# A change to a kernel

A Trainium2 kernel in raw Bass. Each change is traced through the code before it is run; then its result is given, and at the end why.

## The inputs

From the reference program:

~~~python
kernel_name = 'mk_recurrent_d2_jaxref_r8_5c15aa'
~~~

The reference program's inputs, by name, type and shape:

~~~text
L0_attn_hidden_states: float32 [8, 256, 256]
L0_attn_qkv_w: float32 [6144, 256]
L0_attn_out_w: float32 [256, 2048]
L0_attn_gate_w: float32 [2048, 256]
L0_attn_norm_w: float32 [2048]
L0_ffn_weight: int8 [256, 256]
L0_ffn_w_scale: float32 [256, 1]
L0_ffn_bias: float32 [256]
L1_attn_Wq: float32 [256, 256]
L1_attn_bq: float32 [256]
L1_attn_Wk: float32 [256, 256]
L1_attn_bk: float32 [256]
L1_attn_Wv: float32 [256, 256]
L1_attn_bv: float32 [256]
L1_attn_Wo: float32 [256, 256]
L1_attn_bo: float32 [256]
L1_ffn_expert_bias: float32 [8]
L1_ffn_gate_w: float32 [8, 256]
L1_ffn_w1: float32 [8, 128, 256]
L1_ffn_w2: float32 [8, 256, 128]
L1_ffn_w3: float32 [8, 128, 256]
L1_ffn_sw1: float32 [128, 256]
L1_ffn_sw2: float32 [256, 128]
L1_ffn_sw3: float32 [128, 256]
~~~

## The kernel

This version passes the check below. Parts that the changes do not touch are left out, as marked.

~~~python
from contextlib import ExitStack
import concourse.bass as bass
from concourse import mybir
ALU = mybir.AluOpType
ACT = mybir.ActivationFunctionType
AX = mybir.AxisListType
F32 = mybir.dt.float32
F32R = mybir.dt.float32r
F16 = mybir.dt.float16
BF16 = mybir.dt.bfloat16
I8 = mybir.dt.int8
I32 = mybir.dt.int32
U32 = mybir.dt.uint32
P = 128
BATCHES, SEQ, HID = 8, 256, 256
TOK = BATCHES * SEQ
TILES = TOK // P
CH = HID // P
HEADS0, D0 = 32, 64
PAIRS = HEADS0 // 2
GROUP = 512
GROUPS = TOK // GROUP
# ... lines 23 to 25 left out
STEPS = PAIRS * GROUPS
# ... lines 27 to 33 left out
BT = SEQ // P
UNITS = BT * (EX // EG)
QKVR = 3 * HID + EXPERTS
def wait(eng, sem, value):
    if isinstance(value, int) and value <= 0:
        return
    eng.wait_ge(sem, value)
def slopes():
# ... lines 42 to 47 stand in the diff
        def ksb(name, shape, dt):
            return keep.enter_context(nc.sbuf_tensor(name, shape, dt))
        bank = [keep.enter_context(nc.psum_tensor("bank0", [P, 512], F32))]
# ... lines 51 to 59 left out
        identb = ksb("identb", [P, P], BF16)
        ones = ksb("ones", [P, 1], F32)
# ... lines 62 to 69 left out
        with ExitStack() as layer0:
            def sb(name, shape, dt):
                return layer0.enter_context(nc.sbuf_tensor(name, shape, dt))
            ssq = sb("ssq", [P, TOK], F32)
# ... lines 74 to 76 left out
            mv = sb("mv", [P, TILES, 2], F32)
            rstd = sb("rstd", [P, TILES], F32)
            wb = sb("wb", [P, CH, HID], BF16)
            w_sc = sb("w_sc", [P, HID], F32)
            bias = sb("bias", [P, HID], F32)
# ... lines 82 to 100 left out
def normalise(nc, bank, x, ident, identb, ones, xn_hi, xn_lo, decay, ssq, acc, mv, rstd, wb, w_sc, bias,
              stage, w0_in, w_hi, w_lo, w_hi_done, w_split, v_split, q_proj, k_proj, half, x_last_in, wqkv, wqkv_in,
              cleared, rows_d, x_d, w0_d, ffn_w_d, ffn_sc_d, ffn_b_d, wqkv1_d):
    with ExitStack() as ctx:
        def sb(name, shape, dt):
            return ctx.enter_context(nc.sbuf_tensor(name, shape, dt))
        def sem(name):
            return ctx.enter_context(nc.semaphore(name))
# ... lines 109 to 132 left out
        NG = TILES // 4
# ... lines 134 to 136 left out
        def _(sp):
# ... lines 138 to 149 left out
        def _(pool):
# ... lines 151 to 163 left out
            for g in range(NG - 1):
# ... lines 165 to 167 left out
                if g < 2:
# ... lines 169 to 171 left out
                    pool.affine_select(out=decay[:, heads, 0:P], in_=decay[:, heads, 0:P], compare_op=ALU.is_ge,
                                       fill=0.0, base=0, pattern=[[0, HEADS0 // NG], [1, P]],
# ... lines 174 to 187 left out
        def _(dve):
            def moments(g):
                dve.wait_ge(x_in[g], 16)
                for t in range(4 * g, 4 * g + 4):
                    dve.bn_stats(stats[:, t, :], x[:, t, :]).then_inc(stats_done, 1)
                for t in range(4 * g, 4 * g + 4):
                    dve.wait_ge(stats_done, t + 1)
                    dve.bn_aggr(mv[:, t, :], stats[:, t, :]).then_inc(mv_done, 1)
                dve.wait_ge(mv_done, 4 * g + 4)
                s = slice(4 * g, 4 * g + 4)
                dve.tensor_scalar(var[:, s], mv[:, s, 1], 1e-5, None, ALU.add).then_inc(var_done, 1)
# ... lines 199 to 219 left out
        def _(act):
# ... lines 221 to 236 left out
        def _(pe):
# ... lines 238 to 255 left out
def linear_attention(nc, bank, ident, identb, ones, xn1, xn_hi, xn_lo, decay, acc, ssq, x, g16, mv, rstd,
                     wb, w_sc, bias, stage, w_in, w_hi, w_lo, w_hi_done, w_split, v_split, q_proj, k_proj, half,
                     x_last_in, mv1, rstd1, cleared, rows_d, w0_d):
    with ExitStack() as ctx:
        def sb(name, shape, dt):
            return ctx.enter_context(nc.sbuf_tensor(name, shape, dt))
        def sem(name):
            return ctx.enter_context(nc.semaphore(name))
# ... lines 264 to 273 left out
        th = sb("th", [P, 2, GROUP], F32)
# ... lines 275 to 282 left out
        ms_first = sb("ms_first", [P, BT], F32)
# ... lines 284 to 302 left out
        g_act = sem("g_act")
# ... lines 304 to 336 left out
        acc_done = sem("acc_done")
        block = ctx.enter_context(nc.Block())
        LINKS = 13
# ... lines 340 to 345 stand in the diff
            return tensor[:, 2 * b:2 * b + 2] if isinstance(b, int) else tensor[:, bass.ds(2 * b, 2)]
        @block.sync
        def _(sp):
            def load(pair, i):
                wait(sp, w_split, pair - 1)
                wait(sp, wo_ready, pair - 1)
                sp.dma_start(stage[i][:], w0_d[pair]).then_inc(w_in[i], 16)
            sp.wait_ge(cleared, 16)
# ... lines 354 to 360 left out
        def _(pool):
            def split(pair, i):
                pool.wait_ge(w_hi_done, pair + 1)
                wide = stage[i][:, 0:CH * COLS].rearrange("p (c n) -> p c n", c=CH)
                for cols, done in ((slice(2 * P, 3 * P), v_split), (slice(0, 2 * P), None),
                                   (slice(3 * P, 4 * P), w_split)):
                    part = pool.tensor_tensor(w_lo[:, i, :, cols], wide[:, :, cols],
                                              w_hi[:, i, :, cols].bitcast(F32), ALU.subtract)
                    if done is not None:
                        part.then_inc(done, 1)
# ... lines 371 to 417 left out
        def _(act):
# ... lines 419 to 422 left out
            def queries(n):
                act.wait_ge(q_proj, n + 1)
                wait(act, q_low, n)
                act.activation(q[:], bank[0][:], ACT.Silu).then_inc(q_act, 1)
                act.wait_ge(q_act, n + 1)
                wait(act, scored, 4 * n)
                act.activation(q_hi[:], q[:], ACT.Copy).then_inc(q_high, 1)
            def keys(n):
                act.wait_ge(k_proj, n + 1)
                wait(act, k_low, n)
                act.activation(k[:], bank[1][:], ACT.Silu).then_inc(k_act, 1)
                act.wait_ge(k_act, n + 1)
                act.activation(k_hi[:], k[:], ACT.Copy).then_inc(k_high, 1)
# ... lines 436 to 502 left out
        def _(dve):
            def out_weights(pair, i, turn):
                wait(dve, wo_split, pair - 1)
                dve.wait_ge(w_in[i], 16 * (turn + 1))
                dve.tensor_scalar(wo[i][:], stage[i][:, CH * COLS:CH * COLS + HID],
                                  stage[i][:, WROW - 1:WROW], 0.5, ALU.mult, ALU.mult).then_inc(wo_ready, 1)
            def decays(t, j, pair):
# ... lines 510 to 513 left out
                dve.tensor_tensor(aw[:, j, 2 * P:3 * P], bank[SCORE[j]][:, 2 * P:3 * P],
                                  decay[:, head, 0:P], ALU.mult).then_inc(decayed, 1)
            def low_queries(n):
                dve.wait_ge(q_high, n + 1)
                wait(dve, scored, 4 * n)
                dve.tensor_tensor(q_lo[:], q[:], q_hi[:].bitcast(F32), ALU.subtract).then_inc(q_low, 1)
            def low_keys(n):
                dve.wait_ge(k_high, n + 1)
                wait(dve, scored, 4 * n)
                dve.tensor_tensor(k_lo[:], k[:], k_hi[:].bitcast(F32), ALU.subtract).then_inc(k_low, 1)
            def gates(t, s):
                dve.wait_ge(squared, t + 1)
                dve.wait_ge(g_act, t + 1)
                wait(dve, gated_split, t)
                dve.scalar_tensor_tensor(gated[:], th[:, s % 2], 1.0, bank[4][:], ALU.add, ALU.mult)\
                    .then_inc(gated_done, 1)
# ... lines 530 to 538 stand in the diff
                    dve.wait_ge(int8_step, k + n)
                if s == 0:
                    dve.tensor_copy(mean_now[:], sequence(mv, b)[:, :, 0]).then_inc(int8_step, 1)
# ... lines 542 to 556 left out
                if s == 2:
# ... lines 558 to 566 left out
                    dve.tensor_scalar(q16[:], xq[:], -ROUND, None, ALU.add).then_inc(int8_step, 1)
# ... lines 568 to 582 left out
                if s == 7:
                    dve.wait_ge(z_tanh, b + 1)
                    dve.tensor_scalar(sg16, thz[:], 0.5, 0.5, ALU.mult, ALU.add).then_inc(int8_step, 1)
                    link(13)
                    dve.tensor_tensor(sequence(g16, b), z16[:], sg16, ALU.mult)
            def last_moments():
# ... lines 589 to 591 left out
                for m in range(GT):
                    dve.wait_ge(moment_step, m + 1)
                    dve.bn_aggr(mv[:, TILES - GT + m, :], stats[:, m, :]).then_inc(moment_step, 1)
# ... lines 595 to 597 left out
            def centre(s):
# ... lines 599 to 601 left out
                for m in range(GT):
                    t = 2 * EARLY + GT * s + m
                    last = dve.tensor_scalar(xn[:, m, :], x[:, t, :], mv[:, t, 0:1], rstd[:, t:t + 1],
                                             ALU.subtract, ALU.mult)
# ... lines 606 to 612 stand in the diff
                dve.wait_ge(rms_first_done, 1)
                for m in range(BT):
                    last = dve.scalar_tensor_tensor(xn[:, m, :], acc[:, m, :], rms_first[:, m:m + 1], g16[:, m, :],
                                                    ALU.mult, ALU.mult)
                last.then_inc(branch_first_done, 1)
            def first_moments():
# ... lines 619 to 625 left out
                dve.tensor_scalar(var[:, 0:BT], mv1[:, 0:BT, 1], 1e-5, None, ALU.add).then_inc(moment_step, 1)
# ... lines 627 to 631 left out
            def low_x(i):
                dve.wait_ge(x_high, i + 1)
                c = slice((EARLY + i) * SEQ, (EARLY + i + 1) * SEQ)
                dve.tensor_tensor(xn_lo[:, :, c], bank[5][:].rearrange("p (c n) -> p c n", c=CH),
                                  xn_hi[:, :, c].bitcast(F32), ALU.subtract).then_inc(x_low, 1)
# ... lines 637 to 688 left out
        def _(pe):
            def columns(n, s, what, out, done):
                i, g = s % 2, s % BODY // 2
                toks = slice(g * GROUP, (g + 1) * GROUP)
# ... lines 693 to 725 left out
            def values(n, s, it):
                for i in range(2):
# ... lines 728 to 732 left out
                    for m in range(2):
                        tile = GT * (s % BODY // 2) + 2 * i + m
                        toks = slice(tile * P, (tile + 1) * P)
# ... lines 736 to 742 left out
            def scores(t):
# ... lines 744 to 746 left out
                for b in range(2):
                    at = b * SEQ
                    for o, keys, n in ((0, at, SEQ), (SEQ, at + P, P)):
                        queries = slice(at + SEQ - n, at + SEQ)
                        for a, m in ((k_hi, q_hi), (k_hi, q_lo), (k_lo, q_hi)):
                            for h in range(2):
                                part = pe.matmul(bank[SCORE[2 * b + h]][:, o:o + n], a[rows(h), keys:keys + P],
                                                 m[rows(h), queries],
                                                 start=(a is k_hi and m is q_hi), stop=(a is k_lo))
                                if o and a is k_lo:
                                    part.then_inc(scored, 1)
            def attend(t, s):
# ... lines 759 to 763 left out
                for b in range(2):
                    for tile in range(2):
                        for h in range(2):
                            r = slice(D0 * h, D0 * (h + 1))
# ... lines 768 to 770 left out
                                             start=(tile == 0), stop=(tile == 1))
                last.then_inc(attended, 1)
# ... lines 773 to 779 stand in the diff
                pe.wait_ge(gated_done, BODY * b + 3)
                for m in range(BT):
                    for c in range(CH):
                        last = pe.transpose(bank[4][:].bitcast(BF16)[:, c * SEQ + m * P:c * SEQ + (m + 1) * P],
                                            q16[:, m, c * P:(c + 1) * P], identb[:])
                last.then_inc(q_turned, 1)
            def linear(b):
                pe.wait_ge(int8_step, LINKS * b + 10)
                pe.wait_ge(gated_done, BODY * b + 5)
                for m in range(BT):
                    for c in range(CH):
# ... lines 791 to 805 stand in the diff
                for s in range(BODY):
                    t = it * BODY + s
                    first = isinstance(it, int) and it == 0
# ... lines 809 to 811 left out
                    if not more:
                        pe.wait_ge(k_act, STEPS)
                        sum_squares(0, BT)
                    if s in (4, 6):
                        pe.wait_ge(int8_step, LINKS * it + s // 2 + 8)
# ... lines 817 to 844 left out
            with pe.Fori(1, STEPS // BODY - 1) as it:
                steps(it)
            steps(STEPS // BODY - 1, True)
            pe.wait_ge(ms_first_done, 1)
            sum_squares(BT, TILES - GT)
# ... lines 850 to 859 stand in the diff
ROUTED = 2 * TOK // P + EXPERTS
# ... lines 861 to 869 stand in the diff
    if g == TWOS - 1:
        return [g + 1, g + 2]
# ... lines 872 to 877 stand in the diff
    return g if g < TWOS or g == AT else 0 if g == TWOS else g - 1
def layer_one(nc, bank, two, x, xn, acc, g16, mv, rstd, ident, identb, ones, wqkv, wqkv_in, cleared, rows_d, parts_d,
              wo_d, bq_d, bk_d, bv_d, bo_d, ebias_d, w13_d, w2_d, out_d):
    ctx = ExitStack()
    def sb(name, shape, dt):
        return ctx.enter_context(nc.sbuf_tensor(name, shape, dt))
    def sem(name):
        return ctx.enter_context(nc.semaphore(name))
# ... lines 886 to 896 left out
    w2_hi = sb("w2_hi", [P, EX, HID], F32R)
# ... lines 898 to 906 stand in the diff
    flat = wqkv[:].rearrange("p c n -> p (c n)")
# ... lines 908 to 910 left out
    ms = sb("ms", [P, TILES], F32)
# ... lines 912 to 921 left out
    before = sb("before", [P, P], BF16)
# ... lines 923 to 968 left out
    at = sb("at", [P, 2, TILES], F32)
# ... lines 970 to 975 stand in the diff
    raw_in = [sem(f"raw_in{i}") for i in range(2)]
# ... lines 977 to 986 left out
    raw_split = sem("raw_split")
# ... lines 988 to 1004 left out
    route = sem("route")
# ... lines 1006 to 1016 left out
    oT_done = sem("oT_done")
    wo_done = sem("wo_done")
    s1_done = sem("s1_done")
    scaled = sem("scaled")
    rows_out = [sem(f"rows_out{i}") for i in range(4)]
    gx_in = [sem(f"gx_in{i}") for i in range(3)]
    x_turned = sem("x_turned")
    gx_high = sem("gx_high")
    gx_low = sem("gx_low")
# ... lines 1026 to 1045 left out
    STAGED = ("w13", 2), ("w2", 3, 9), ("w13", 0), ("w13", 1), ("w2", 0, 3)
    LINKS = 24
# ... lines 1048 to 1073 left out
    def _(sp):
        sp.dma_start(bq[:], bq_d).then_inc(w_in, 16)
        sp.dma_start(bk[:], bk_d).then_inc(w_in, 16)
        sp.dma_start(bv[:], bv_d).then_inc(w_in, 16)
        sp.dma_start(ebias[:], ebias_d).then_inc(w_in, 16)
        for i, what in enumerate(STAGED):
            wait(sp, raw_split, i - 1)
# ... lines 1081 to 1087 left out
            if i == 1:
                sp.dma_start(wo[:], wo_d.rearrange("(c p) n -> p c n", p=P)).then_inc(wo_in, 16)
                sp.dma_start(bo[:], bo_d).then_inc(wo_in, 16)
        def load_rows(j):
            if j == 0:
                sp.wait_ge(wv_split, 1)
                sp.wait_ge(wqkv_split, 1)
                for r in range(4):
                    sp.wait_ge(rows_out[r], 16 * (2 * TILES // 4))
            wait(sp, x_turned, j - 2)
            sp.dma_start(gx[:, j % 3], rows_d[2 * P * j:2 * P * j + 2 * P].rearrange("(t p) d -> p t d", p=P))\
                .then_inc(gx_in[j % 3], 16)
        def store_part(i):
            sp.wait_ge(ys_done, i + 1)
            sp.dma_start(parts_d[pair_rows(i)].rearrange("(t p) d -> p t d", p=P), ys[:, i % 3])\
                .then_inc(y_out[i % 3], 16)
        def load_shared(q):
            if q == 0:
                wait_parts_stored(sp)
            wait(sp, gy_done, q - 1)
            sp.dma_start(yg[:, q % 2, 2], parts_d.rearrange("(t p) n -> p t n", p=P)
                         [:, ROUTED + 2 * q:ROUTED + 2 * q + 2]).then_inc(shared_in[q % 2], 16)
        def store(q):
            sp.wait_ge(xo_done, q + 1)
# ... lines 1112 to 1126 left out
        for i in range(2):
            sp.wait_ge(stored[i], 16 * BATCHES // 2)
    @block.gpsimd
    def _(pool):
        def constants():
# ... lines 1132 to 1139 left out
            pool.affine_select(out=causal[:].rearrange("p (i n) -> p i n", i=2),
                               in_=causal[:].rearrange("p (i n) -> p i n", i=2), compare_op=ALU.is_ge,
                               fill=-1e30, base=0, pattern=[[0, 2], [-1, P]], channel_multiplier=1)\
# ... lines 1143 to 1152 left out
        def split_staged(i):
            pool.wait_ge(raw_high, i + 1)
            src, (hi, lo) = stage_views(i, w13_hi, w13_lo)
            n = src.shape[1]
            for e in range(n):
                last = pool.tensor_tensor(lo[:, e], src[:, e], hi[:, e].bitcast(F32), ALU.subtract)
            last.then_inc(raw_split, 1)
        def roots():
            pool.wait_ge(ms_done, 1)
            pool.tensor_tensor(rms[:], ms[:], half[:], ALU.pow).then_inc(rms_done, 1)
        def add_branch(b):
            pool.wait_ge(branch_done, b)
            pool.tensor_tensor(x[:, 2 * b:2 * b + 2], x[:, 2 * b:2 * b + 2], branch, ALU.add).then_inc(x1_done, 1)
        def power(b):
            pool.wait_ge(var_done, b)
            pool.tensor_tensor(rstd[:, 2 * b:2 * b + 2], var[:], half[:, 0:BT], ALU.pow).then_inc(rstd_done, 1)
        def centre(b):
            wait(pool, xT_done, b)
            pool.wait_ge(rstd_done, b)
            for m in range(BT):
                i = 2 * b + m
                pool.tensor_scalar(xn[:, m, :], x[:, i, :], mv[:, i, 0:1], rstd[:, i:i + 1],
                                   ALU.subtract, ALU.mult).then_inc(xn_done, 1)
        def spread_values(b):
            for t in range(BT):
                pool.wait_ge(v_read[t], b + 1)
            pool.wait_ge(w_in, 64)
            wait(pool, pv_done, b - 1)
            for t in range(BT):
                for m in range(2):
                    last = pool.tensor_tensor(
                        vm[:, b % 2, t, :, m, m * D1:(m + 1) * D1],
                        acc[:, 2 * b + t].rearrange("p (q m d) -> p q m d", m=2, d=D1)[:, :, m, :],
                        bv[:].rearrange("p (q m d) -> p q m d", m=2, d=D1)[:, :, m, :], ALU.add)
            last.then_inc(vm_done, 1)
        def spread_sums(b, f):
            pool.wait_ge(inverted, 2 * b + f + 1)
            wait(pool, rsum_turned, b)
            heads = slice(f * HH, (f + 1) * HH)
            for t in range(BT):
                wide = rinv[:, t, heads].rearrange("p (h o) -> p h o", o=1).to_broadcast([P, HH, D1])
                last = pool.tensor_tensor(rsum[:, t, heads, :], wide, one[:].to_broadcast([P, HH, D1]), ALU.mult)
            last.then_inc(rsum_done, 1)
        def send_rows(u):
# ... lines 1197 to 1210 stand in the diff
            wait(pool, gy_done, q - 1)
            for c in range(2):
                for m in range(BT):
                    pool.indirect_dma_start(yg[:, q % 2, c, m], None, parts_d,
                                            bass.IndirectOffsetOnAxis(ap=at_i[:, c, 2 * q + m:2 * q + m + 1], axis=0))\
                        .then_inc(yg_in[q % 2], 16)
        def pair_parts(q):
            pool.wait_ge(yg_in[q % 2], 64 * (q // 2 + 1))
            pool.tensor_tensor(yg[:, q % 2, 0], yg[:, q % 2, 0], yg[:, q % 2, 1], ALU.add).then_inc(y_paired, 1)
        def add(q):
            pool.wait_ge(prod_done, q + 1)
            wait(pool, stored[q % 2], 16 * (q // 2))
            pool.tensor_tensor(xo[:, q % 2], x[:, 2 * q:2 * q + 2], gy[:, q % 2].rearrange("p (t n) -> p t n", t=BT),
                               ALU.add).then_inc(xo_done, 1)
# ... lines 1225 to 1227 left out
        pool.memset(vm[:], 0.0).then_inc(tabled, 1)
        add_branch(1)
# ... lines 1230 to 1276 stand in the diff
            dve.wait_ge(consts, 8)
            dve.memset(one[:], 1.0).then_inc(biases, 1)
# ... lines 1279 to 1281 left out
            dve.tensor_scalar(par[:, 1:2], row_i[:, 1:2], 0.25, None, ALU.mult).then_inc(consts, 1)
            dve.tensor_scalar(par[:, 0:1], row_i[:, 0:1], -0.25, 0.25, ALU.mult, ALU.add).then_inc(consts, 1)
# ... lines 1284 to 1286 left out
            for m in range(2):
                dve.tensor_scalar(bqm[:, m, :], bq[:], par[:, m:m + 1], None, ALU.mult).then_inc(biases, 1)
            dve.wait_ge(biases, 3)
        def split_qkv():
            dve.wait_ge(wqkv_high, 1)
# ... lines 1292 to 1298 stand in the diff
            wait(dve, x1_done, b - 1)
            for m in range(BT):
                last = dve.scalar_tensor_tensor(branch[:, m, :], acc[:, 2 * b + m, :], rms[:, 2 * b + m:2 * b + m + 1],
                                                g16[:, 2 * b + m, :], ALU.mult, ALU.mult)
            last.then_inc(branch_done, 1)
        def moments(b):
            dve.wait_ge(x1_done, b)
            for m in range(BT):
                dve.bn_stats(stats[:, m, :], x[:, 2 * b + m, :]).then_inc(stats_done, 1)
            dve.wait_ge(stats_done, BT * b)
            for m in range(BT):
                dve.bn_aggr(mv[:, 2 * b + m, :], stats[:, m, :]).then_inc(mv_done, 1)
            dve.wait_ge(mv_done, BT * b)
            dve.tensor_scalar(var[:], mv[:, 2 * b:2 * b + 2, 1], 1e-5, None, ALU.add).then_inc(var_done, 1)
        def low_x(b):
            dve.wait_ge(hi_done, b + 1)
            c = slice(b * SEQ, (b + 1) * SEQ)
            dve.tensor_tensor(xl[:, :, c], bank[0][:].rearrange("p (c n) -> p c n", c=CH),
                              xh[:, :, c].bitcast(F32), ALU.subtract).then_inc(lo_done, 1)
        def queries(b, c):
            dve.wait_ge(qk_proj, 2 * b + c + 1)
            for m in range(2):
                last = dve.tensor_scalar(qm[:, m, c, :], bank[0][:, 0:SEQ], par[:, m:m + 1],
                                         bqm[:, m, c:c + 1], ALU.mult, ALU.add)
            last.then_inc(q_done, 1)
# ... lines 1324 to 1407 left out
        def router_tiles():
# ... lines 1409 to 1413 left out
            dve.tensor_scalar(tiles_i[:], count_i[:], 7, None, ALU.logical_shift_right).then_inc(route, 1)
            link(11)
            dve.tensor_copy(tilesf[:], tiles_i[:]).then_inc(route, 1)
            link(12)
            wide = tilesf[:].rearrange("p (o e) -> p o e", o=1).to_broadcast([P, EXPERTS, EXPERTS])
            dve.tensor_tensor(spread8, less[:], wide, ALU.mult).then_inc(route, 1)
            link(13)
            dve.tensor_reduce(begin[:], spread8, AX.X, ALU.add).then_inc(route, 1)
            link(14)
            dve.tensor_tensor(end[:], begin[:], tilesf[:], ALU.add).then_inc(route, 1)
            wide = begin[:].rearrange("p (o e) -> p o e", o=1).to_broadcast([P, TILES, EXPERTS])
            dve.scalar_tensor_tensor(posf, wide, float(P), by_tile(bank[0][:, 0:TE]), ALU.mult, ALU.add)\
                .then_inc(route, 1)
# ... lines 1427 to 1429 left out
            last.then_inc(route, 1)
            for c in range(2):
                last = dve.tensor_tensor(shares[:, c], choice[:, c], score, ALU.mult)
            last.then_inc(route, 1)
            link(18)
            dve.tensor_reduce(at[:], picked, AX.X, ALU.add).then_inc(route, 1)
            dve.tensor_reduce(share[:], shares, AX.X, ALU.add).then_inc(route, 1)
            link(20)
            dve.tensor_copy(at_i[:], at[:]).then_inc(route, 1)
            for c in range(2):
                last = dve.tensor_tensor(scale[:, c], share[:, c], rstd[:], ALU.mult)
            last.then_inc(route, 1)
            dve.tensor_tensor(behind, numberf[:].rearrange("p (j o) -> p j o", o=1).to_broadcast([P, ROUTED, EXPERTS]),
                              end[:].rearrange("p (o e) -> p o e", o=1).to_broadcast([P, ROUTED, EXPERTS]),
                              ALU.is_ge).then_inc(route, 1)
            link(23)
# ... lines 1446 to 1451 stand in the diff
            dve.tensor_tensor(ysum(q), ysum(q), yg[:, q % 2, 2], ALU.add).then_inc(y_added, 1)
        def gate(q):
            dve.wait_ge(thy_done, q + 1)
            wait(dve, xo_done, q - 1)
            dve.scalar_tensor_tensor(gy[:, q % 2], thy[:], 1.0, ysum(q).rearrange("p t n -> p (t n)"), ALU.add, ALU.mult)\
                .then_inc(gy_done, 1)
        def multiply(q):
            dve.wait_ge(gy_done, q + 1)
            dve.wait_ge(s1_done, q + 1)
            dve.scalar_tensor_tensor(gy[:, q % 2], acc[:, 2 * q:2 * q + 2].rearrange("p t n -> p (t n)"), 0.5, gy[:, q % 2],
                                     ALU.mult, ALU.mult).then_inc(prod_done, 1)
        def experts():
# ... lines 1464 to 1472 stand in the diff
                if SHARED2 <= i + 2 < PARTS2:
                    low_rows(i + 2)
                if i == PARTS2 - 1:
                    maxima(AT)
            maxima(AT + 1)
# ... lines 1478 to 1480 left out
        constants()
        layer0_branch(1)
# ... lines 1483 to 1489 stand in the diff
                experts()
            for m in range(TWOS):
# ... lines 1492 to 1519 stand in the diff
                    invert_sums(b, 1)
                for q in range(BATCHES):
                    if g == SUMMED[q]:
                        sum_parts(q)
                    if g == SUMMED[q] + 1:
# ... lines 1525 to 1531 left out
    def _(act):
        def high_qkv(v):
            act.wait_ge(wqkv_in, 16)
            part = slice(v * 2 * HID, QKVR if v else 2 * HID)
            act.activation(wqkv_hi[:, :, part], wqkv[:, :, part], ACT.Copy).then_inc(wqkv_high, 1)
        def high_staged(i):
            act.wait_ge(raw_in[i % 2], 16 * (i // 2 + 1))
            src, (hi, lo) = stage_views(i, w13_hi, w13_lo)
            act.activation(hi, src, ACT.Copy).then_inc(raw_high, 1)
# ... lines 1541 to 1544 left out
        def keys(b, c):
            act.wait_ge(qk_proj, 2 * b + c + 1)
            act.wait_ge(q_done, 2 * b + c + 1)
            if (b, c) == (0, 0):
                act.wait_ge(w_in, 64)
            act.activation(kT[:, c, :], bank[0][:, SEQ:2 * SEQ], ACT.Identity, bias=bk[:, c:c + 1])\
                .then_inc(k_done, 1)
# ... lines 1552 to 1562 left out
        def exps(g):
# ... lines 1564 to 1568 left out
            if m in (0, TWOS // 2):
                wait(act, inverted, 2 * b - 1 + 2 * m // TWOS)
            s = score_banks(g)
            for i in range(2):
# ... lines 1573 to 1576 left out
                last = act.activation(prob[:, r, 2 * P:3 * P], s[:, i, 2 * P:3 * P], ACT.Exp, bias=nmax[:, n, 0:1],
                                      accum_out=sums[:, 0, h:h + 1])
            last.then_inc(exp_done, 1)
        def copy_heads(b):
# ... lines 1581 to 1586 stand in the diff
            wait(act, up_done, i - 1)
# ... lines 1588 to 1593 stand in the diff
                           scale=0.5).then_inc(tanh_done, 1)
        def high_hidden(i):
            act.wait_ge(h_turned, i + 1)
            wait(act, y_done, i - 1)
# ... lines 1598 to 1607 stand in the diff
        def gate(q):
            act.wait_ge(y_added, q + 1)
            wait(act, gy_done, q)
            act.activation(thy[:], ysum(q).rearrange("p t n -> p (t n)"), ACT.Tanh, scale=0.5).then_inc(thy_done, 1)
# ... lines 1612 to 1634 left out
        for b in range(BATCHES):
            if b == CUT:
                experts()
            for m in range(TWOS):
# ... lines 1639 to 1659 stand in the diff
        copy_heads(BATCHES - 1)
    @block.tensor
    def _(pe):
        def three(out, a_hi, a_lo, b_hi, b_lo, first, last):
# ... lines 1664 to 1669 stand in the diff
                pe.wait_ge(q_done, 2)
                pe.wait_ge(k_done, 2)
# ... lines 1672 to 1677 left out
        def project_qk(b, f):
            if f == 0:
                if b < 2:
                    pe.wait_ge(lo_done, BATCHES if b else 1)
                else:
                    pe.wait_ge(s1_done, b - 1)
                    pe.wait_ge(route, 16)
# ... lines 1685 to 1687 left out
            toks = slice(b * SEQ, (b + 1) * SEQ)
# ... lines 1689 to 1807 left out
        def down(i, chosen_by):
# ... lines 1809 to 1812 left out
            if i == 1:
                pe.wait_ge(s1_done, CUT)
# ... lines 1815 to 1841 left out
        def experts():
            expert = {}
            product(CUT - 1, len(ORDER) - 4)
# ... lines 1845 to 1853 stand in the diff
                if SHARED2 <= i + 2 < PARTS2:
                    turn_rows(i + 2)
                if i == PARTS2 - 1:
                    scores(AT)
                if i >= 2:
# ... lines 1859 to 1864 stand in the diff
        pe.wait_ge(wv_split, 1)
# ... lines 1866 to 1869 left out
        for b in range(BATCHES):
            if b == CUT:
                experts()
            for m in range(TWOS):
# ... lines 1874 to 1887 left out
                if b and b != CUT:
# ... lines 1889 to 1891 left out
                        project_out(b - 1)
# ... lines 1893 to 1901 stand in the diff
        project_out(BATCHES - 1)
# ... lines 1903 to 1947 left out
~~~

## The check

Each version is built for the chip and then run in the instruction-level simulator with its race detector on. The run must end, and the outputs must be finite and agree with the reference within bounds. A version can fail by a data race, a semaphore race, a deadlock, NaN or inf, wrong values, a read of memory that it has not written, or a refusal by the build. The simulator fills memory that was never written with NaN and refuses most reads of bytes that still belong to an earlier tile. The race detector takes semaphore waits and drains, with what follows from them, as order. Queue order serves between TensorE's matmuls and transposes, except in the row-tile case below; on another engine it does not order a compute instruction's write after an earlier compute instruction's read, whatever the distance. It also counts as data races, when nothing orders them, two engines on one PSUM bank and 32-partition quadrant, reads included; two matmuls from different row tiles of one tiling mode into one bank and quadrant; and two Pool instructions in which different Q7 cores both read or both write the same 16 partitions, the cores being counted from each operand's start partition. A wait on an engine's compute instruction covers its earlier compute instructions. Most reads of SBUF or PSUM bytes last written under another tensor's name are refused, padding included.

## Change 1, to the kernel above

~~~diff
--- before.py
+++ after.py
@@ -42,6 +42,7 @@
     base = 1.0 / 2.0 ** (8.0 / HEADS0)
     factor = 1.0 - 0 / (32 - 1 + 1e-05) + 1e-05
     return [base ** (h + 1.0) * factor for h in range(HEADS0)]
+WIDE = 32
 def build(nc, x_d, w0_d, ffn_w_d, ffn_sc_d, ffn_b_d, wqkv1_d, wo1_d, bq_d, bk_d, bv_d, bo_d,
           ebias_d, w13_d, w2_d, out_d):
     with ExitStack() as keep:
@@ -340,6 +341,10 @@
         SCORE = (2, 3, 6, 7)
         def late(it, s):
             return isinstance(it, int) and it == 0 and s < (BATCHES - EARLY) // 2
+        def at_end(t):
+            return isinstance(t, int) and t >= STEPS - 3
+        def out_bank(t, u):
+            return bank[0 if u and at_end(t) else 5]
         def rows(h):
             return slice(h * D0, (h + 1) * D0)
         def sequence(tensor, b):
@@ -530,9 +535,10 @@
             def accumulate(t, s, u):
                 dve.wait_ge(out_done, 2 * t + u + 1)
                 wait(dve, acc_done, 2 * t + u - 1)
+                out = out_bank(t, u)
                 m = GT * (s // 2) + 2 * u
                 part = acc[:, m:m + 2, :].rearrange("p t n -> p (t n)")
-                dve.tensor_tensor(part, bank[5][:], part, ALU.add).then_inc(acc_done, 1)
+                dve.tensor_tensor(part, out[:], part, ALU.add).then_inc(acc_done, 1)
             def int8_layer(b, s):
                 k = LINKS * b
                 def link(n):
@@ -606,7 +612,7 @@
                 last.then_inc(xn_done, 1)
             def first_squares():
                 dve.wait_ge(squares_summed, BT)
-                dve.tensor_scalar(ms_first[:], bank[1][:, 0:BT], 1.0 / (HEADS0 * D0), 1e-5, ALU.mult, ALU.add)\
+                dve.tensor_scalar(ms_first[:], bank[1][:, 0:BT * WIDE:WIDE], 1.0 / (HEADS0 * D0), 1e-5, ALU.mult, ALU.add)\
                     .then_inc(ms_first_done, 1)
             def first_branch():
                 dve.wait_ge(acc_done, 2 * (STEPS - BODY + 2))
@@ -773,7 +779,8 @@
             def sum_squares(m0, m1):
                 pe.wait_ge(ssq_added, STEPS - BODY + 2 * ((m1 + GT - 1) // GT))
                 for m in range(m0, m1):
-                    pe.matmul(bank[1][:, m:m + 1], ssq[:, m * P:(m + 1) * P], ones[:], start=True, stop=True)\
+                    pe.matmul(bank[1][:, m * WIDE:(m + 1) * WIDE], ssq[:, m * P:(m + 1) * P],
+                              ones[:].to_broadcast([P, WIDE]), start=True, stop=True)\
                         .then_inc(squares_summed, 1)
             def turn_quantised(b):
                 pe.wait_ge(int8_step, LINKS * b + 9)
@@ -791,15 +798,21 @@
                         last = pe.matmul(bank[4][:, m * HID:(m + 1) * HID], qT[:, c, m * P:(m + 1) * P],
                                          wb[:, c, :], start=(c == 0), stop=(c == CH - 1))
                 last.then_inc(linear_done, 1)
+            def fill(n):
+                for _ in range(n):
+                    pe.matmul(bank[2][:], identb[:], wb[:].rearrange("p c n -> p (c n)"), start=True, stop=True)
             def back(t, s, pair, u):
                 i = s % 2
                 pe.wait_ge(gated_split, t + 1)
                 pe.wait_ge(wo_split, pair + 1)
-                wait(pe, acc_done, 2 * t + u)
+                wait(pe, acc_done, 2 * t + u - (at_end(t) and 2 * t + u > 2 * STEPS - 6))
+                if at_end(t) and 2 * t + u == 2 * STEPS - 5:
+                    pe.wait_ge(g_act, STEPS)
+                out = out_bank(t, u)
                 for m in range(2):
                     toks = slice((2 * u + m) * P, (2 * u + m + 1) * P)
                     for a, b in ((gated_hi, wo_hi), (gated_hi, wo_lo), (gated_lo, wo_hi)):
-                        last = pe.matmul(bank[5][:, m * HID:(m + 1) * HID], a[:, s % 2, toks], b[i][:],
+                        last = pe.matmul(out[:, m * HID:(m + 1) * HID], a[:, s % 2, toks], b[i][:],
                                          start=(a is gated_hi and b is wo_hi), stop=(a is gated_lo))
                 last.then_inc(out_done, 1)
             def steps(it, last=False):
@@ -850,10 +863,12 @@
             attend(STEPS - 1, BODY - 1)
             for u in range(2):
                 back(STEPS - 2, BODY - 2, PAIRS - 2, u)
+            fill(10)
             for u in range(2):
                 back(STEPS - 1, BODY - 1, PAIRS - 1, u)
             sum_squares(TILES - GT, TILES)
 ORDER = [8 * k + i for k in range(HEADS1 // 8) for i in (0, 2, 4, 6, 1, 3, 5, 7)]
+STAGED_AT = [(0, 3), (0, 5), (1, 2), (1, 4), (1, 6)]
 TWOS = len(ORDER) // 2
 STEPS1 = TWOS * BATCHES
 SHARED = TILES
@@ -861,9 +876,9 @@
 PARTS = SHARED + ROUTED
 SHARED2 = SHARED // 2
 PARTS2 = PARTS // 2
-CUT = 5
+CUT = 4
 AT = TWOS * CUT
-SUMMED = [AT + 3 + 5 * q // 2 for q in range(BATCHES)]
+SUMMED = [AT + after for after in (4, 8, 11, 15, 18, 22, 27, 30)]
 def ahead(g):
     if g < TWOS - 1:
         return [g + 1]
@@ -872,6 +887,8 @@
     if g + 2 >= STEPS1 or g < AT <= g + 2:
         return []
     return [g + 2]
+def later(b):
+    return (6, 7) if b == 0 else (4, 6) if b == 1 else (3, 5)
 def place_of(g):
     return 0 if g < TWOS else (g + (g < AT)) % 2
 def scored_before(g):
@@ -898,9 +915,9 @@
     w2_lo = sb("w2_lo", [P, EX, HID], F32R)
     with nc.sbuf_tensor("raw", [P, 2, PIECE], F32) as raw:
         pass
-    xs = sb("xs", [P, 4, HID], F32)
-    ys = sb("ys", [P, 3, BT, HID], F32)
-    th = sb("th1", [P, 2, BT, P], F32)
+    xs = sb("xs", [P, 12, HID], F32)
+    ys = xs[:, 0:6].rearrange("p (r t) n -> p r t n", t=BT)
+    th = xs[:, 8:10].rearrange("p r (t n) -> p r t n", t=BT)
     wqkv_hi = sb("wqkv_hi", [P, CH, QKVR], F32R)
     wqkv_lo = sb("wqkv_lo", [P, CH, QKVR], F32R)
     wo = sb("w_out1", [P, CH, HID], F32)
@@ -970,6 +987,7 @@
     at_i = sb("at_i", [P, 2, TILES], I32)
     share = sb("share", [P, 2, TILES], F32)
     scale = sb("scale", [P, 2, TILES], F32)
+    shift = sb("shift", [P, 2, TILES], F32)
     owner = sb("owner", [P, ROUTED], F32)
     owner_i = sb("owner_i", [P, ROUTED], I32)
     w_in = sem("w1_in")
@@ -1197,14 +1215,10 @@
             c, t, r = u % 2, u // 2, u % 4
             if u == 0:
                 pool.wait_ge(route, LINKS)
-                pool.wait_ge(raw_split, len(STAGED))
                 pool.wait_ge(cleared, 32)
-            wait(pool, rows_out[r], 16 * (u // 4))
-            pool.tensor_scalar(xs[:, r], x[:, t], mv[:, t, 0:1], scale[:, c, t:t + 1], ALU.subtract, ALU.mult)\
-                .then_inc(scaled, 1)
             pool.wait_ge(scaled, u + 1)
             pool.indirect_dma_start(rows_d, bass.IndirectOffsetOnAxis(ap=at_i[:, c, t:t + 1], axis=0),
-                                    xs[:, r], None).then_inc(rows_out[r], 16)
+                                    xs[:, u % 8], None).then_inc(rows_out[r], 16)
         def fetch_parts(q):
             if q == 0:
                 wait_parts_stored(pool)
@@ -1230,47 +1244,71 @@
         power(1)
         centre(1)
         split_values()
+        add_branch(2)
+        power(2)
         tables()
         pool.wait_ge(tabled, 3)
         spread_values(0)
         for b in range(2, BATCHES):
-            add_branch(b)
-            power(b)
             centre(b)
+            if b + 1 < BATCHES:
+                add_branch(b + 1)
+                power(b + 1)
             if b == 3:
                 spread_values(1)
-            if b - 2 < len(STAGED):
-                split_staged(b - 2)
         spread_sums(0, 0)
-        sent = 0
-        for b in range(1, CUT):
+        split_staged(0)
+        split_staged(1)
+        spread_sums(0, 1)
+        spread_values(2)
+        split_staged(2)
+        spread_sums(1, 0)
+        split_staged(3)
+        split_staged(4)
+        for b in range(2, CUT):
             spread_sums(b - 1, 1)
             spread_values(b + 1)
-            if b > 1:
-                for u in range(5):
-                    send_rows(sent)
-                    sent += 1
+            for u in range(8):
+                send_rows(16 * (b - 2) + u)
             spread_sums(b, 0)
-            for u in range(5 if b > 1 else 2):
-                send_rows(sent)
-                sent += 1
+            for u in range(8, 16):
+                send_rows(16 * (b - 2) + u)
         spread_sums(CUT - 1, 1)
         spread_values(CUT + 1)
         fetch_parts(0)
         fetch_parts(1)
-        for q in range(BATCHES):
-            pair_parts(q)
-            if q:
-                add(q - 1)
-                if q + 1 < BATCHES:
-                    fetch_parts(q + 1)
-            for b, f, after in ((CUT, 0, 0), (CUT, 1, 2), (CUT + 1, 0, 3), (CUT + 1, 1, 5), (CUT + 2, 0, 6)):
-                if q == after:
-                    spread_sums(b, f)
-                    if f and b + 2 < BATCHES:
-                        spread_values(b + 2)
-        spread_sums(BATCHES - 1, 1)
-        add(BATCHES - 1)
+        pair_parts(0)
+        spread_sums(4, 0)
+        add(0)
+        fetch_parts(2)
+        pair_parts(1)
+        spread_sums(4, 1)
+        spread_values(6)
+        add(1)
+        fetch_parts(3)
+        pair_parts(2)
+        add(2)
+        fetch_parts(4)
+        spread_sums(5, 0)
+        pair_parts(3)
+        spread_sums(5, 1)
+        spread_values(7)
+        add(3)
+        fetch_parts(5)
+        pair_parts(4)
+        add(4)
+        fetch_parts(6)
+        spread_sums(6, 0)
+        pair_parts(5)
+        add(5)
+        fetch_parts(7)
+        spread_sums(6, 1)
+        pair_parts(6)
+        add(6)
+        spread_sums(7, 0)
+        pair_parts(7)
+        spread_sums(7, 1)
+        add(7)
     @block.vector
     def _(dve):
         def constants():
@@ -1292,7 +1330,7 @@
             dve.tensor_tensor(wqkv_lo[:, :, 0:2 * HID], wqkv[:, :, 0:2 * HID],
                               wqkv_hi[:, :, 0:2 * HID].bitcast(F32), ALU.subtract).then_inc(wqkv_split, 1)
         def squares():
-            dve.tensor_scalar(ms[:], bank[1][:, 0:TILES], 1.0 / (HEADS0 * D0), 1e-5, ALU.mult, ALU.add)\
+            dve.tensor_scalar(ms[:], bank[1][:, 0:TILES * WIDE:WIDE], 1.0 / (HEADS0 * D0), 1e-5, ALU.mult, ALU.add)\
                 .then_inc(ms_done, 1)
         def layer0_branch(b):
             dve.wait_ge(rms_done, 1)
@@ -1446,6 +1484,9 @@
             dve.tensor_reduce(owner[:], behind, AX.X, ALU.add).then_inc(route, 1)
             link(24)
             dve.tensor_scalar(owner_i[:], owner[:], float(EXPERTS - 1), None, ALU.min).then_inc(route, 1)
+            for c in range(2):
+                last = dve.scalar_tensor_tensor(shift[:, c], mv[:, :, 0], -1.0, scale[:, c], ALU.mult, ALU.mult)
+            last.then_inc(route, 1)
         def sum_parts(q):
             dve.wait_ge(y_paired, q + 1)
             dve.wait_ge(shared_in[q % 2], 16 * (q // 2 + 1))
@@ -1464,9 +1505,9 @@
             for i in range(PARTS2 + 2):
                 if i < PARTS2:
                     hidden(i)
-                if i == 0:
+                if i == 1:
                     scale_heads(CUT - 1)
-                if i == 1:
+                if i == 2:
                     finish(CUT - 1)
                 if 1 <= i <= PARTS2:
                     low_hidden(i - 1)
@@ -1483,7 +1524,9 @@
         queries(0, 0)
         moments(1)
         queries(0, 1)
+        layer0_branch(2)
         values(0)
+        moments(2)
         maxima(0)
         for b in range(BATCHES):
             if b == CUT:
@@ -1492,28 +1535,30 @@
                 g, p = TWOS * b + m, m + 1
                 copy_turns(g)
                 if b == 0 and p < BATCHES:
+                    if p + 2 < BATCHES:
+                        layer0_branch(p + 2)
                     low_x(p)
-                    if p + 1 < BATCHES:
-                        layer0_branch(p + 1)
+                if b + 1 < BATCHES:
+                    if m == later(b)[0] + 1:
+                        queries(b + 1, 0)
+                    if m == later(b)[1] + 1:
+                        queries(b + 1, 1)
+                if b and m == 0 and later(b - 1)[1] == TWOS - 1:
+                    queries(b, 1)
                 if b and b != CUT and m == 3:
                     finish(b - 1)
                 for k in ahead(g):
                     maxima(k)
                 if b == 0 and p < BATCHES:
                     values(p)
-                    if p + 1 < BATCHES:
-                        moments(p + 1)
+                    if p + 2 < BATCHES:
+                        moments(p + 2)
                 if b and b != CUT and m == 1:
                     scale_heads(b - 1)
                 if b == 1 and m == 0:
                     router_choices()
                 if b == 1 and m == 3:
                     router_tiles()
-                if b + 1 < BATCHES:
-                    if m == (6 if b == 0 else 4):
-                        queries(b + 1, 0)
-                    if m == (7 if b == 0 else 5):
-                        queries(b + 1, 1)
                 if m == 4:
                     invert_sums(b, 0)
                 if m == TWOS - 1:
@@ -1581,6 +1626,14 @@
             act.wait_ge(pv_done, b + 1)
             wait(act, oT_done, b)
             act.activation(oS[:], bank[5][:], ACT.Copy).then_inc(oS_done, 1)
+        def scale_rows(u):
+            c, t, r = u % 2, u // 2, u % 4
+            if u == 0:
+                act.wait_ge(route, LINKS + 2)
+                act.wait_ge(raw_split, len(STAGED))
+            wait(act, rows_out[r], 16 * (u // 4 - 1))
+            act.activation(xs[:, u % 8], x[:, t], ACT.Identity, bias=shift[:, c, t:t + 1], scale=scale[:, c, t:t + 1])\
+                .then_inc(scaled, 1)
         def high_rows(i):
             j = i - SHARED2
             act.wait_ge(x_turned, j + 1)
@@ -1588,6 +1641,9 @@
             act.activation(gathered(xh, j), bank[1 + i % 2][:].rearrange("p (t c n) -> p t c n", t=BT, c=CH), ACT.Copy)\
                 .then_inc(gx_high, 1)
         def tanh(i):
+            if i == 0:
+                for r in range(4):
+                    act.wait_ge(rows_out[r], 16 * (2 * TILES // 4))
             act.wait_ge(up_done, i + 1)
             wait(act, tu_done, i - 1)
             act.activation(th[:, i % 2], bank[3 + i % 2][:].rearrange("p (t n) -> p t n", t=BT)[:, :, 0:P], ACT.Tanh,
@@ -1598,10 +1654,6 @@
             act.activation(hT_hi[:, i % 2], bank[6 + i % 2][:, 0:2 * P].rearrange("p (t n) -> p t n", t=BT), ACT.Copy)\
                 .then_inc(h_high, 1)
         def copy_part(i):
-            if i == 0:
-                act.wait_ge(raw_split, len(STAGED))
-                for r in range(4):
-                    act.wait_ge(rows_out[r], 16 * (2 * TILES // 4))
             act.wait_ge(y_done, i + 1)
             wait(act, y_out[i % 3], 16 * (i // 3))
             act.activation(ys[:, i % 3].rearrange("p t n -> p (t n)"), y_bank(i)[:], ACT.Copy).then_inc(ys_done, 1)
@@ -1639,21 +1691,28 @@
                 g, p = TWOS * b + m, m + 1
                 if b == 0 and p < BATCHES:
                     high_x(p)
+                if (b, m) == (0, TWOS - 1):
+                    keys(1, 0)
                 if g + 1 < STEPS1 and g + 1 != AT:
                     exps(g + 1)
                 if b == 0 and p < BATCHES:
                     values(p)
                     router_exp(p, 0)
                     router_exp(p, 1)
-                    if p in (2, 3, 4, 5, 6):
-                        high_staged(p - 2)
                 if b and b != CUT and m == 0:
                     copy_heads(b - 1)
                 if b + 1 < BATCHES:
-                    if m == (6 if b == 0 else 4):
+                    if b and m == later(b)[0] + 1:
                         keys(b + 1, 0)
-                    if m == (7 if b == 0 else 5):
+                    if m == later(b)[1] + 1:
                         keys(b + 1, 1)
+                if b and m == 0 and later(b - 1)[1] == TWOS - 1:
+                    keys(b, 1)
+                if (b, m) in STAGED_AT:
+                    high_staged(STAGED_AT.index((b, m)))
+                if 2 <= b < CUT:
+                    for u in range(2):
+                        scale_rows(16 * (b - 2) + 2 * m + u)
                 for q in range(BATCHES):
                     if g == SUMMED[q]:
                         gate(q)
@@ -1664,6 +1723,10 @@
             pe.matmul(out, a_hi, b_hi, start=first, stop=False)
             pe.matmul(out, a_hi, b_lo, start=False, stop=False)
             return pe.matmul(out, a_lo, b_hi, start=False, stop=last)
+        def fill(n):
+            for _ in range(n):
+                pe.matmul(bank[5][:].rearrange("p (i n) -> p i n", i=4), identb[:],
+                          identb[:].rearrange("p (o n) -> p o n", o=1).to_broadcast([P, 4, P]), start=True, stop=True)
         def turn_x(b):
             wait(pe, xn_done, BT * b)
             if b == 1:
@@ -1845,9 +1908,9 @@
             for i in range(PARTS2 + 2):
                 if i < PARTS2:
                     expert[i] = up(i)
-                if i == 0:
+                if i == 1:
                     turn_sums(CUT - 1)
-                if i == 1:
+                if i == 2:
                     project_out(CUT - 1)
                 if 1 <= i <= PARTS2:
                     turn_hidden(i - 1)
@@ -1859,6 +1922,7 @@
                     down(i - 2, expert.pop(i - 2))
             scores(AT + 1)
         turn_x(0)
+        fill(7)
         pe.wait_ge(ms_done, 1)
         pe.wait_ge(wqkv_split, 1)
         project_qk(0, 0)
@@ -1893,9 +1957,9 @@
                 if b == 1 and m == 3:
                     count()
                 if b + 1 < BATCHES:
-                    if m == (6 if b == 0 else 4):
+                    if m == later(b)[0]:
                         project_qk(b + 1, 0)
-                    if m == (7 if b == 0 else 5):
+                    if m == later(b)[1]:
                         project_qk(b + 1, 1)
         product(BATCHES - 1, len(ORDER) - 4)
         turn_sums(BATCHES - 1)
~~~

### Trace

1. The hunks in order.
- Layer 0: `out_bank` sends the last u=1 outputs to bank 0. `accumulate` reads that bank. The squares spread over bank 1 with `WIDE`=32. `fill` writes bank 2. `back` changes its `acc_done` wait and adds one on `g_act`.
- Constants: `STAGED_AT`, `CUT` 5 to 4, `SUMMED`, `later`.
- `xs` grows to 12 slots, and `ys` and `th` become views of it. `shift` is new.
- Pool: `send_rows` loses its scaling, its `raw_split` wait and its `rows_out` wait. The Pool program is reordered.
- DVE: `squares` strides by 32, `shift` is written, and the moments, branches and queries move.
- ACT: `scale_rows` is new, the `rows_out` waits move to `tanh(0)`, and keys and staging move.
- PE: `fill(7)` writes bank 5, `turn_sums` and `project_out` in `experts` move by one, and projection follows `later`.

2. Does bank 5 or bank 0 get overwritten before its accumulation? Let S=STEPS=64 and X=2t+u.
- X=122 waits `acc_done` 122 and writes bank 5.
- X=123 waits 122 plus `g_act` 64 and writes bank 0.
- X=124 waits 123, which covers the bank 5 read of 122.
- X=125 waits 124, which covers the bank 0 read of 123. X=126 and 127 repeat the pattern.

Bank 0's last Silu reader is `queries(63)`. Its place before the 64th gate on ACT is in left-out lines. The bank counts close.

3. Squares: m=15 writes columns 480 to 511, exactly the end of bank 1. `0:BT*WIDE:WIDE` reads columns 0 and 32, which are the outputs for m=0 and 1. `ones` is broadcast with step 0 as a read, and all 128 partitions come from dim 0. The PE waits `ms_first_done` before it writes bank 1 again. Closed.

4. `fill(10)` writes bank 2 after `attend(STEPS-1)`. The attend consumes `aw`, whose producers read the score banks, so those reads precede it if its left-out wait is on `decayed`. `identb` and `wb` are BF16 and `wb` flattens to 512 columns. Layer one's `fill(7)` gives 4×128=512 columns in bank 5, before any printed head product there. Both are legal matmuls.

5. Who owns the bytes of `xs`? Before, 4+6+2 KiB were used; now 12 slots of 1 KiB. Rows use slots 0 to 7, `ys` uses 0 to 5, `th` uses 8 and 9. `scale_rows(0)` waits `raw_split` 5, so the older `raw` bytes are free. `tanh(0)` waits all four `rows_out` at 16*8=128, and `copy_part(0)` follows it on ACT. All three views carry one tensor name. Closed.

6. Is `shift` complete before use? `link(24)` precedes `owner_i`, which makes 25, and `shift` makes 26. `scale_rows(0)` waits `LINKS + 2`=26. `scale` was incremented before `link(23)`, so its read in `shift` is ordered. Bias and scale are [P,1] pointers, which ScalarE accepts.

7. Staging: loads 0 and 1 need no split. `high_staged` runs at (0,3), (0,5), (1,2), (1,4), (1,6). Load 2 waits `raw_split` 1, given by Pool after `spread_sums(0,0)`. Load 4 waits 3, given before `spread_sums(1,0)`. No cycle appears.

8. Branches: DVE makes branch 2 before `values(0)`. Pool runs `split_values()` before `add_branch(2)`, so the value weights do not wait on `power(2)`. `moments(2)` writes `var` after `x1_done` 2, a Pool increment behind `power(1)`. Later, `add_branch(3)` follows `power(2)` in the same way. The single `branch` and `var` buffers stay ordered.

9. Queries: b=0 projects at m=6 and 7; DVE consumes at (0,7) and (1,0), ACT likewise. b=1 projects at 4 and 6, b=2 at 3 and 5. Row 3 of b=2 waits `s1_done` 2, which `finish(1)` at m=3 can supply. The order of projection within that trip is partly left out, but nothing printed forms a cycle.

10. `scale_rows` runs for u=0 to 31 over b=2 and 3. The old code waited `rows_out[r]` at `16 * (u // 4)` before reusing both slot and semaphore, so one DMA per semaphore was in flight. The new code writes `xs[:, u % 8]` after `wait(act, rows_out[r], 16 * (u // 4 - 1))`, while `r` is still `u % 4`. By hand:
- u=0 (r=0): wait value -16, no wait. Pool issues DMA 0, +16 on `rows_out[0]`.
- u=4 (r=0): wait value 0, no wait. Pool waits only `scaled` 5, then issues DMA 4 on the same `rows_out[0]`.
- u=8 (r=0): ACT waits `rows_out[0]` >= 16, then writes slot 0, which DMA 0 reads.

11. Can something hold DMA 4 until DMA 0 has finished? `send_rows` now waits only `route` and `cleared` at u=0, and `scaled`. The loop `for u in range(8)` issues 0 to 7 with no `rows_out` wait between them. So both DMAs can be in flight and their increments are unordered. The Trainium skill's DMA page states that two DMAs in flight on one semaphore can let a wait for the first pass on the other's engine completions, and it gives no completion order between DMAs on one queue. The wait of 16 can therefore be met by different increments.

12. Does this persist? At u=16, the wait is for 48 on `rows_out[0]`, while DMA 12, the fourth, may also be in flight beside DMA 8, the third. At u=31, `rows_out[3]` is waited at 96 while DMAs 23 and 27 (the sixth and seventh) can overlap. The final wait of 128 takes every increment and is sound. The intermediate ones are not.

13. Pool's tail: `spread_sums(4,0)` precedes `add(0)`, and `pair_parts(1)` precedes `spread_sums(4,1)`; the inversions fall at AT+4 and AT+7 and the sums at AT+4 and AT+8. `spread_sums(7,1)` precedes `add(7)`, so the last output projection is not held by that addition. Fetches reuse a buffer after the matching `gy_done`. `multiply` call sites are left out. No deadlock shows.

14. The fault met first is the shared `rows_out[r]` with two scatters outstanding, from u=8 in sequence 2. It is structural: no schedule adds the missing order. If the semaphore check orders DMAs of the Pool queue, it would go unseen; the pages give no such order. Slot reuse as a data race is the consequence of the same wait and ranks second. The forecast is a semaphore race.

Verdict before the run: it fails with a semaphore race (chance of passing: 27 in 100).

### Result

The version failed with a semaphore race.

~~~text
SemaphoreRace: Activation (I-6718) waits for semaphore $217 rows_out0 >= 16, which can be met by Pool (I-5087) (incremented it to 16) and also by Pool (I-5103) (incremented it to 32): on hardware the wait may pass after either.
~~~

## Trying a fix

Steps 10 and 11 found it: Activation's `rows_out0 >= 16` is `scale_rows(8)`; the Pool increments to 16 and 32 are scatters 0 and 4. `send_rows` must hold each scatter until its semaphore's earlier ones land; this covers every `r`, and the eight slots remain.

~~~diff
--- before.py
+++ after.py
@@ -1218,4 +1218,5 @@
                 pool.wait_ge(cleared, 32)
             pool.wait_ge(scaled, u + 1)
+            wait(pool, rows_out[r], 16 * (u // 4))
             pool.indirect_dma_start(rows_d, bass.IndirectOffsetOnAxis(ap=at_i[:, c, t:t + 1], axis=0),
                                     xs[:, u % 8], None).then_inc(rows_out[r], 16)
~~~

Scatter 4 now issues after Pool has seen 16, so its increment is ordered after the one that `scale_rows(8)` counts; the same holds through u=31. Each Pool wait rests only on scatters already issued, so it adds no cycle, and no semaphore or memory is added. The final 128 still counts eight scatters per semaphore. The remaining risk is a later fault in the reordered experts or tail, partly in left-out lines, that the early stop hid. Chance of passing: 73 in 100.

The patched version passed the check.

The run confirms that the wait on Pool clears the race, and that no second fault stops the check; the patched version was not run on a chip. It cures the fault. It gives up some overlap: at most four scatters are outstanding, one per semaphore, though eight slots stand ready. Waiting for `16 * (u // 4)` in `scale_rows` instead would give the same order, but would let scaling run ahead less.

## Why change 1 failed

The deciding rule is on the Trainium skill's page "DMA: Bandwidth & Descriptors": DMAs in flight on one semaphore can fill each other's count. Before the change, the wait for `16 * (u // 4)` stood ahead of each scaling, and the scatter waited for that scaling, so one scatter per semaphore was outstanding. A chip could be harmed too: ScalarE could overwrite slot 0 while scatter 0 still reads it (not run).

The trace in hindsight. The forecast was right. Steps 10 and 11 decided it, and the later counts in step 12 recount correctly (48 at u=16, 96 at u=31, 128 at the end). The result settles step 14's doubt whether the semaphore check orders DMAs of the Pool queue: it does not order the increments of two scatters in flight on one semaphore. Step 4 leans on the unseen `decayed` wait in `attend`, step 2 on the unseen place of `queries(63)` on ACT, and step 9 on the unseen increment of `s1_done` when it says `finish(1)` "can supply" it. The patched version passed, so none of these hid a fault that the check finds. The slot overwrite that step 14 ranks second comes from the same wait; the patched version removes it too.

To carry over. When a change deepens a buffer ring that DMAs read or write, compare the slot modulus with the semaphore modulus, and check that a later DMA on that semaphore is issued only after the wait has passed or after the DMAs that the wait counts have landed. The patch takes the second way: scatter 4 may be issued before the wait in `scale_rows(8)` passes, but not before scatter 0 has landed.
